# A change to a kernel

A Trainium2 kernel in Tile. Each change is traced through the code before it is run; then its result is given, and at the end why.

## The inputs

From the reference program:

~~~python
kernel_name = 'mk_seq_preln_d2_jaxref_r4_9938b0'
~~~

The reference program's inputs, by name, type and shape:

~~~text
L0_attn_x: float32 [4, 1024, 256]
L0_attn_W_qkv: float32 [256, 768]
L0_attn_W_out: float32 [256, 256]
L0_ffn_gate_w: float32 [256, 8]
L0_ffn_gate_b: float32 [8]
L0_ffn_rw1: float32 [8, 256, 512]
L0_ffn_rb1: float32 [8, 512]
L0_ffn_rw2: float32 [8, 256, 512]
L0_ffn_rb2: float32 [8, 512]
L0_ffn_rw3: float32 [8, 512, 256]
L0_ffn_rb3: float32 [8, 256]
L0_ffn_sw1: float32 [2, 256, 512]
L0_ffn_sb1: float32 [2, 512]
L0_ffn_sw2: float32 [2, 256, 512]
L0_ffn_sb2: float32 [2, 512]
L0_ffn_sw3: float32 [2, 512, 256]
L0_ffn_sb3: float32 [2, 256]
L1_attn_wq: float32 [256, 256]
L1_attn_bq: float32 [256]
L1_attn_wk: float32 [256, 256]
L1_attn_bk: float32 [256]
L1_attn_wv: float32 [256, 256]
L1_attn_bv: float32 [256]
L1_attn_wo: float32 [256, 256]
L1_attn_bo: float32 [256]
L1_attn_gamma: float32 [256]
L1_attn_beta: float32 [256]
L1_ffn_gate_w: float32 [256, 8]
L1_ffn_experts: float32 [8, 256, 256]
~~~

## The kernel

This version passes the check below. Parts that the changes do not touch are left out, as marked.

~~~python
from contextlib import ExitStack
import concourse.bass as bass
import concourse.tile as tile
from concourse import mybir
from concourse._compat import with_exitstack
from concourse.masks import make_identity
F32 = mybir.dt.float32
F32R = mybir.dt.float32r
BF16 = mybir.dt.bfloat16
I32 = mybir.dt.int32
U32 = mybir.dt.uint32
AF = mybir.ActivationFunctionType
ALU = mybir.AluOpType
AX = mybir.AxisListType
PSUM = bass.MemoryType.PSUM
P = 128
D = 256
NB = 4
S = 1024
# ... lines 20 to 24 left out
DH = 16
WIN = 64
E = 8
FF = 512
NF = FF // P
CAP = S // E
EPS = 1e-5
CLIP = 1e-6
NEG = -1e30
@with_exitstack
def two_layers(
# ... lines 36 to 57 left out
    bk: bass.AP,
# ... lines 59 to 67 left out
):
    nc = tc.nc
    mm = nc.tensor.matmul
    const = ctx.enter_context(tc.tile_pool(name="const", bufs=1))
    small = ctx.enter_context(tc.tile_pool(name="small", bufs=3))
# ... lines 73 to 75 left out
    def two_banks():
        return psa.tile([P, 1024], F32, tag="two", name="two")
# ... lines 78 to 81 left out
    def one_bank():
        turns.append(0)
        return acc_bank() if len(turns) % 2 else misc_bank()
    turns = []
    x_rows = x_in.rearrange("b s d -> (b s) d")
    out_rows = out.rearrange("b s d -> (b s) d")
# ... lines 88 to 92 left out
    ident = const.tile([P, P], F32, tag="ident", name="ident")
    make_identity(nc, ident)
    identb = const.tile([P, P], BF16, tag="identb", name="identb")
    make_identity(nc, identb)
# ... lines 97 to 100 left out
    nc.gpsimd.affine_select(
        out=dsel,
        in_=dsel,
        compare_op=ALU.not_equal,
        fill=1.0,
        base=-DH,
        pattern=[[-32, 4], [0, 32]],
        channel_multiplier=1,
    )
    minus_row = const.tile([P, 1], F32, tag="minus_row", name="minus_row")
    nc.vector.tensor_reduce(minus_row, dsel, AX.X, ALU.max, negate=True)
# ... lines 112 to 124 left out
    def normalise_steps(
        u: int, xnT, base: int, each=None, into=None, bank=one_bank
    ):
        for j in range(UT):
# ... lines 129 to 133 left out
            if each is not None:
                each(i, xn)
            tp = bank()
            for kc in range(2):
                nc.tensor.transpose(tp[:, kc * P : (kc + 1) * P], xn[:, kc * P : (kc + 1) * P], ident)
            nc.scalar.copy(
                xnT[:, :, (i - base) * P : (i - base + 1) * P],
# ... lines 141 to 143 left out
    with ExitStack() as lc:
        wpool = lc.enter_context(tc.tile_pool(name="a0_w", bufs=1))
        pool = lc.enter_context(tc.tile_pool(name="a0", bufs=2))
        ST = S // P
        WK = WIN + P
# ... lines 149 to 153 left out
        with tc.tile_pool(name="a0_raw", bufs=1) as rpool:
            for n in range(2):
# ... lines 156 to 159 left out
                )
                w_t = wpool.tile([P, 2, D], F32, name=f"wqk_t{n}")
                for kc in range(2):
                    for j in range(2):
                        half = slice(j * P, (j + 1) * P)
                        (nc.vector if j else nc.gpsimd).tensor_copy(
                            w_t[:, kc, half].rearrange("p (r g d) -> p g r d", r=4, d=DH),
                            w_raw[:, kc, half].rearrange("p (g r d) -> p g r d", r=4, d=DH),
                        )
# ... lines 169 to 184 stand in the diff
        nc.gpsimd.affine_select(
            out=spread.rearrange("p (r c) -> p r c", r=4)[:, :, :DH],
            in_=spread.rearrange("p (r c) -> p r c", r=4)[:, :, :DH],
            compare_op=ALU.not_equal, fill=1.0,
            base=0, pattern=[[-32, 4], [-1, DH]], channel_multiplier=1,
        )
        nc.vector.tensor_reduce(low_rows, spread, AX.X, ALU.max)
        q_buf, k_buf = [], []
        for n in range(2):
            q = wpool.tile([P, 4, S], F32, name=f"qT{n}")
            nc.gpsimd.memset(q[:, 1::2], 0.0)
            q_buf.append(q)
# ... lines 197 to 199 left out
            k_buf.append(k)
        vals = {}
        def project(u: int):
            b, uu = divmod(u, S // UN)
            ahead = list(range((u + 1) * UT, (u + 4) * UT)) if u in (1, 4) else []
            xnT = pool.tile([P, 2, UN], F32, tag="xnT", name="xnT_a0")
            yield from normalise_steps(u, xnT, u * UT, bank=misc_bank)
            cols = slice(uu * UN, (uu + 1) * UN)
            q, k = q_buf[b % 2], k_buf[b % 2]
            for n in range(2):
                for j in range(2):
                    ps = two_banks()[:, :UN]
                    for kc in range(2):
                        mm(
# ... lines 214 to 219 left out
                    if n:
# ... lines 221 to 224 left out
                        nc.scalar.copy(high, ps)
                    else:
                        high = q[:, 2 * j, cols]
                        nc.scalar.activation(high, ps, AF.Copy, scale=DH**-0.5)
                    for r in range(4):
                        nc.sync.dma_start(
                            out=(k if n else q)[32 * r : 32 * r + DH, 2 * j + 1, cols],
                            in_=high[32 * r + DH : 32 * r + 32],
# ... lines 233 to 237 left out
            for jp in range(UT // 2):
                ps = two_banks()
                for jj in range(2):
                    j = 2 * jp + jj
                    for kc in range(2):
                        mm(
# ... lines 244 to 249 left out
                for jj in range(2):
                    v = pool.tile([P, H, 32], F32, tag="v0", name="v0", bufs=11)
                    nc.gpsimd.memset(v[:, :, DH:], 1.0)
                    nc.vector.tensor_copy(
                        v[:, :, :DH],
                        ps[:, jj * 512 : jj * 512 + D].rearrange("p (h d) -> p h d", d=DH),
                    )
                    vals[u * UT + 2 * jp + jj] = v
                for t in ahead[:2]:
                    note(t)
                del ahead[:2]
                yield
            if u in (1, 4):
# ... lines 263 to 308 stand in the diff
            nc.tensor.transpose(ps[:H, :P], tops.pop(i).rearrange("p r g -> p (r g)"), ident)
            topT = small.tile([H, P], F32, tag="topT", name="topT")
            nc.vector.tensor_copy(topT, ps[:H, :P])
            for r in range(4):
                nc.sync.dma_start(
                    out=q_buf[b % 2][32 * r + DH : 32 * r + DH + 1, :, t * P : (t + 1) * P],
                    in_=topT[4 * r : 4 * r + 4, :],
                )
# ... lines 317 to 323 stand in the diff
            heads = pt.rearrange("p r g c -> p (r g) c")
            nc.gpsimd.affine_select(
                out=heads[:, :, :P], in_=heads[:, :, :P], compare_op=ALU.is_ge, fill=0.0,
                base=0, pattern=[[0, 8], [1, P]], channel_multiplier=-1,
            )
            nc.gpsimd.affine_select(
                out=heads[:, :, WIN:n], in_=heads[:, :, WIN:n], compare_op=ALU.is_ge, fill=0.0,
                base=-1, pattern=[[0, 8], [-1, n - WIN]], channel_multiplier=1,
            )
            return pt
        def sums(i: int, gp: int, pt, before, oT_ps):
            for gg in range(2):
                g = 2 * gp + gg
                for r in range(4):
                    mm(
                        oT_ps[32 * r : 32 * r + 32, g * P : (g + 1) * P],
                        lhsT=vals[i][:, 4 * g + r, :],
                        rhs=pt[:, r, gg, :P],
                        start=True,
                        stop=(before is None),
                        skip_group_check=True,
                    )
                if before is None:
                    continue
                for r in range(4):
                    mm(
                        oT_ps[32 * r : 32 * r + 32, g * P : g * P + WIN],
                        lhsT=vals[i - 1][:, 4 * g + r, :],
                        rhs=before[:, r, gg, P:],
                        start=False,
                        stop=True,
                        skip_group_check=True,
                    )
        def put_out(i: int, oT):
            ps = misc_bank()
            for g in range(4):
                nc.tensor.transpose(ps[:, g * P : (g + 1) * P], oT[:, g * P : (g + 1) * P], ident)
            by_head = ps.rearrange("p (h c) -> p h c", h=H)
            rec = small.tile([P, H, 1], F32, tag="rec0", name="rec0")
            nc.vector.reciprocal(rec[:, :, 0], by_head[:, :, DH])
            c = pool.tile([P, D], F32, tag="ctx", name="ctx0")
            nc.vector.tensor_tensor(
                c.rearrange("p (h d) -> p h d", h=H),
                by_head[:, :, :DH],
                rec.to_broadcast([P, H, DH]),
# ... lines 369 to 372 left out
            for kc in range(2):
                nc.tensor.transpose(ps[:, kc * P : (kc + 1) * P], c[:, kc * P : (kc + 1) * P], ident)
            cT = pool.tile([P, 2, P], F32, tag="cT", name="cT0")
            nc.scalar.copy(cT.rearrange("p k t -> p (k t)"), ps[:, :D])
            yield
            y_ps = misc_bank()
            for kc in range(2):
                mm(y_ps[:, :D], lhsT=cT[:, kc, :], rhs=wo_t[:, kc, :], start=(kc == 0), stop=(kc == 1))
# ... lines 381 to 384 left out
        def some(n: int):
            for _ in range(n):
                jobs = outs or between
                if jobs and next(jobs[0], jobs) is jobs:
# ... lines 389 to 398 left out
        for i in range(AHEAD):
            for gp in range(2):
                maxima(i, gp)
# ... lines 402 to 404 left out
        for i in range(NT + 1):
            if i % UT == 1:
# ... lines 407 to 409 left out
                between.clear()
# ... lines 411 to 415 left out
            for gp in range(2):
                if i < NT:
                    pts[i, gp] = weigh(i, gp)
                if i:
                    sums(
                        last, gp, pts[last, gp],
                        pts.get((last - 1, gp)) if last % ST else None, oT_ps,
                    )
                some(1)
                if m < NT:
                    maxima(m, gp)
                some(2 - gp)
# ... lines 428 to 430 left out
            if i:
                oT = work.tile([P, 512], F32, tag="oT", name="oT0", bufs=2)
                nc.scalar.copy(oT, oT_ps)
# ... lines 434 to 437 left out
    def paced(ins, other):
        tc.add_manual_dep(
            ins,
# ... lines 441 to 446 left out
    fdram = fc.enter_context(tc.tile_pool(name="f1_d", bufs=1, space=bass.MemoryType.DRAM))
    GB = 2
    GE = GB * E
    TB = S // P
    GT = GB * TB
# ... lines 452 to 454 left out
    nc.gpsimd.iota(expert_no_i, pattern=[[1, E]], base=0, channel_multiplier=0)
# ... lines 456 to 458 left out
    nc.vector.tensor_scalar(first_slot, expert_no, float(CAP), -1.0, ALU.mult, ALU.add)
    place1_i = fpool.tile([P, 1], I32, name="place1_i")
    nc.gpsimd.iota(place1_i, pattern=[[0, 1]], base=1, channel_multiplier=1)
# ... lines 462 to 465 left out
    y_d = [fdram.tile([E * CAP + 1, D], F32, name=f"y_d{b}") for b in range(NB)]
    rank_d = [fdram.tile([S * E, 1], F32, name=f"rank_d{b}") for b in range(GB)]
    none = fpool.tile([P, S * E // P], F32, name="none")
    nc.gpsimd.memset(none, 0.0)
    for b in range(GB):
        nc.gpsimd.dma_start(out=rank_d[b].rearrange("(p n) o -> p (n o)", p=P), in_=none)
    for b in range(NB):
        nc.gpsimd.dma_start(
            out=y_d[b][E * CAP :, :].rearrange("o (p n) -> (o p) n", p=4), in_=none[:4, :]
# ... lines 475 to 478 left out
    with ExitStack() as lc:
        wpool = ffn0.enter_context(tc.tile_pool(name="f0_w", bufs=1))
        spool = ffn0.enter_context(tc.tile_pool(name="f0_s", bufs=2))
# ... lines 482 to 515 left out
        nc.gpsimd.iota(down_i, pattern=[[-1, E]], base=E, channel_multiplier=0)
# ... lines 517 to 520 left out
        nc.gpsimd.affine_select(
            out=before_m, in_=before_m, compare_op=ALU.is_ge, fill=0.0,
            base=-1, pattern=[[1, P]], channel_multiplier=-1,
# ... lines 524 to 527 left out
        nc.gpsimd.iota(full_i, pattern=[[P, NT]], base=0, channel_multiplier=0)
# ... lines 529 to 655 left out
        first = load_expert(spool, sw1[0], sw2[0], sw3[0])
# ... lines 657 to 686 left out
        ps = one_bank()
        pos_ps = ps[:, : (NT + 1) * E].rearrange("p (i e) -> p i e", e=E)
        mm(
            pos_ps[:, :NT, :], lhsT=before_m, rhs=marks, start=True, stop=False,
            skip_group_check=True,
        )
        for i in range(NT):
            mm(
# ... lines 695 to 699 left out
                skip_group_check=True,
# ... lines 701 to 711 left out
        tiles = wpool.tile([P, 2, E], F32, name="tiles")
# ... lines 713 to 809 left out
        for t0, nt, n in order:
            cols = nt * P
            rows = slice(t0 * P, t0 * P + cols)
# ... lines 813 to 891 left out
    def gate_steps(i0: int, i1: int, bank, lag: int):
# ... lines 893 to 898 left out
        for t in range(i0, i1):
# ... lines 900 to 907 left out
            nc.gpsimd.dma_start(out=xn_d[t // TB][(t % TB) * P : (t % TB + 1) * P, :], in_=xn)
# ... lines 909 to 912 left out
        for j in range(0, i1 - i0, 2):
            pair = xns[j : j + 2]
            ps = bank()
            for h, xn in enumerate(pair):
                for kc in range(2):
                    c = (2 * h + kc) * P
                    nc.tensor.transpose(ps[:, c : c + P], xn[:, kc * P : (kc + 1) * P], ident)
            xT = gpool.tile([P, 4, P], F32, tag="xTg", name="xTg")
            n = 2 * len(pair)
            nc.scalar.copy(xT[:, :n, :].rearrange("p k t -> p (k t)"), ps[:, : n * P])
# ... lines 923 to 925 left out
        ps = bank()
        for j, xT in enumerate(xTs):
            for kc in range(2):
                mm(
# ... lines 930 to 943 left out
    def share_steps(g: int, bank, lag: int):
        mine = gates[:, g * GT : (g + 1) * GT, :]
        by_seq = mine.rearrange("p (b t) e -> p b t e", b=GB)
        for _ in range(8):
            part = small.tile([P, GB, E], F32, tag="part", name="part")
            nc.vector.tensor_reduce(part, by_seq.rearrange("p b t e -> p b e t"), AX.X, ALU.add)
            for _ in range(lag):
                yield 0
            ps = bank()
            mm(
                ps[:, :GE], lhsT=ones1, rhs=part.rearrange("p b e -> p (b e)"),
                start=True, stop=True,
            )
            rc = small.tile([P, GB, 1, E], F32, tag="rc", name="rc")
            nc.vector.reciprocal(rc[:, :, 0, :], ps[:, :GE].rearrange("p (b e) -> p b e", b=GB))
            nc.vector.tensor_tensor(by_seq, by_seq, rc.to_broadcast([P, GB, TB, E]), ALU.mult)
            rsum = small.tile([P, GT, 1], F32, tag="rsum", name="rsum")
            nc.vector.tensor_reduce(rsum[:, :, 0], mine, AX.X, ALU.add)
            nc.vector.reciprocal(rsum, rsum)
            nc.vector.tensor_tensor(mine, mine, rsum.to_broadcast([P, GT, E]), ALU.mult)
            yield 1
    last_xn = []
    def choose_steps(g: int, bank, chosen, after, parts: int = 1):
        by_tile = gpool.tile([P, TB, 2, GE], F32, tag="by_tile", name="by_tile", bufs=1)
        for n in range(2):
            nc.vector.tensor_copy(
                by_tile[:, :, n].rearrange("p t (b e) -> p t b e", b=GB),
                gates[:, g * GT : (g + 1) * GT, :].rearrange("p (b t) e -> p t b e", b=GB),
            )
        yield 0
        cur = gpool.tile([P, 4, S], F32, tag="cur", name="cur", bufs=1)
        for hf in range(2):
            ps = bank()
            for t in range(TB // 2):
                nc.tensor.transpose(
                    ps[:32, t * P : (t + 1) * P],
                    by_tile[:, hf * TB // 2 + t].rearrange("p n e -> p (n e)"),
                    ident,
                )
            nc.vector.tensor_copy(cur[:32, 0, hf * 512 : (hf + 1) * 512], ps[:32, :])
            yield 1
        top_v = gpool.tile([P, 4, 8], F32, tag="top_v", name="top_v", bufs=1)
        top_i = gpool.tile([P, 4, 8], U32, tag="top_i", name="top_i", bufs=1)
        top_f = gpool.tile([P, 4, 8], F32, tag="top_f", name="top_f", bufs=1)
        rounds = CAP // 8
        def of_round(k: int):
            return slice(32 * (k // 4), 32 * (k // 4) + 32), k % 4
        last = []
        def behind(do, *args, **kw):
            with ExitStack() as order:
                for ins in last:
                    order.enter_context(tc.issue_after(ins))
                last[:] = [do(*args, **kw).ins]
        for k in range(rounds):
# ... lines 998 to 1008 left out
            if (k + 1) % (rounds // parts):
                continue
            part = (k + 1) * parts // rounds - 1
            rows = slice(part * P // parts, (part + 1) * P // parts)
            for a in range(4):
                behind(
                    nc.vector.max_index,
                    out=top_i[rows, a, :], in_max=top_v[rows, a, :], in_values=cur[rows, a, :],
                )
                yield 0
            behind(nc.vector.tensor_copy, top_f[rows], top_i[rows])
            ps = bank()
            n = GE // parts
            for k0, top in enumerate((top_v, top_f)):
                for j in range(part * 4 // parts, (part + 1) * 4 // parts):
                    q = slice(32 * j, 32 * j + 32)
                    for h in range(parts):
                        row = 64 * h + 32 * (j % 2) if parts == 2 else 32 * j
                        with ExitStack() as order:
                            if part:
                                order.enter_context(tc.issue_after(newest["ranks"]))
                            mm(
                                ps[row : row + 32, k0 * n : (k0 + 1) * n],
                                lhsT=top[q].rearrange("p a i -> p (a i)"),
                                rhs=ident[q, 32 * j + h : 32 * j + GE : parts],
# ... lines 1034 to 1036 left out
            slot_gate = gpool.tile([P, n], F32, tag=f"slot_gate{part}", name="slot_gate", bufs=1)
            slot_tok = gpool.tile([P, n], F32, tag=f"slot_tok{part}", name="slot_tok", bufs=1)
            slot_row = gpool.tile([P, n], I32, tag=f"slot_row{part}", name="slot_row", bufs=1)
            nc.vector.tensor_copy(slot_tok, ps[:, n : 2 * n])
            nc.vector.tensor_copy(slot_row, slot_tok)
            nc.scalar.copy(slot_gate, ps[:, :n])
            chosen[g, part] = slot_gate, slot_tok, slot_row
            after()
            yield 1
    def take_rows(slots, columns, pool):
# ... lines 1047 to 1056 left out
        newest["rows"] = ga.ins
        return xgs
    def turned(xgs, pool):
        ps = one_bank()
        for h, xg in enumerate(xgs):
            for kc in range(2):
                c = (2 * h + kc) * P
                nc.tensor.transpose(ps[:, c : c + P], xg[:, kc * P : (kc + 1) * P], ident)
        xgT = pool.tile([P, 4, P], F32, tag="xgT", name="xgT", bufs=3)
        nc.scalar.copy(xgT.rearrange("p k t -> p (k t)"), ps)
        return xgT
    def experts_on(g: int, xgs, pool, w_all):
        slot_gate = chosen[g, 0][0]
        def product(m: int, xgT):
            ps = two_banks()
            for h in range(2):
                for kc in range(2):
                    mm(
                        ps[:, h * D : (h + 1) * D],
                        lhsT=xgT[:, 2 * h + kc, :],
                        rhs=w_all[:, (2 * m + h) % E, kc, :],
                        start=(kc == 0),
                        stop=(kc == 1),
                    )
            for h in range(2):
                b, e = divmod(2 * m + h, E)
                yg = pool.tile([P, D], F32, tag="yg", name="yg", bufs=4)
                nc.scalar.activation(
# ... lines 1085 to 1091 stand in the diff
                xgT = turned(xgs[2 * m : 2 * m + 2], pool)
            if m:
                product(m - 1, last)
            last = xgT
    def half_experts(g: int, part: int, m: int, xgs, pool, w_all):
        slot_gate = chosen[g, part][0]
        with ExitStack() as order:
            if part:
                order.enter_context(tc.issue_after(newest["ranks"]))
            xgT = turned(xgs, pool)
        ps = two_banks()
        for c in range(2):
            for kc in range(2):
                for h in range(2):
                    half = slice(64 * h, 64 * h + 64)
                    mm(
                        ps[half, c * D : (c + 1) * D],
                        lhsT=xgT[:, 2 * c + kc, half],
                        rhs=w_all[:, (2 * (m + c) + h) % E, kc, :],
                        start=(kc == 0),
                        stop=(kc == 1),
                    )
        for c in range(2):
            b = (m + c) // (E // 2)
            yg = pool.tile([P, D], F32, tag="yg", name="yg", bufs=4)
            nc.scalar.activation(
                yg, ps[:, c * D : (c + 1) * D], AF.Copy, scale=slot_gate[:, m + c : m + c + 1]
# ... lines 1119 to 1127 stand in the diff
        key = t3("key")
        nc.vector.tensor_scalar(key, rank, float(E), None, ALU.mult)
        nc.vector.tensor_tensor(key, key, expert_no.to_broadcast([P, n, E]), ALU.add)
        best = t3("best", 1)
        nc.vector.tensor_reduce(best[:, :, 0], key, AX.X, ALU.max)
        nc.vector.tensor_tensor(key, key, best.to_broadcast([P, n, E]), ALU.is_equal)
        nc.vector.tensor_tensor(rank, rank, first_slot.to_broadcast([P, n, E]), ALU.add)
        nc.vector.tensor_tensor(key, key, rank, ALU.mult)
        taken = t3("taken", 1)[:, :, 0]
        nc.vector.tensor_scalar(taken, best[:, :, 0], E - 0.5, None, ALU.is_gt)
        src_f = t3("src_f", 1)[:, :, 0]
        nc.vector.tensor_reduce(src_f, key, AX.X, ALU.add)
        nc.vector.scalar_tensor_tensor(
            src_f, src_f, -float(E * CAP), taken, ALU.add, ALU.mult
        )
        nc.vector.tensor_scalar(src_f, src_f, float(E * CAP), None, ALU.add)
# ... lines 1144 to 1152 stand in the diff
            in_=y_d[b][:, :],
# ... lines 1154 to 1160 stand in the diff
            nc.sync.dma_start(
                out=rank[:, b * TB : (b + 1) * TB, :],
                in_=rank_d[b].rearrange("(t p e) o -> p t (e o)", p=P, e=E),
            )
        return rank
    chosen = {}
    with ExitStack() as lc:
        wpool = lc.enter_context(tc.tile_pool(name="a1_w", bufs=1, side="right"))
        apool = lc.enter_context(tc.tile_pool(name="a1_e", bufs=2, side="right"))
# ... lines 1170 to 1178 left out
        for n, w in enumerate((wq, wk)):
# ... lines 1180 to 1182 left out
            nc.vector.tensor_scalar(
                w_t.rearrange("p k (d c) -> p k d c", c=H),
                w_raw.rearrange("p k (c d) -> p k d c", d=DH),
                1.0 if n else DH**-0.5, None, ALU.mult,
# ... lines 1187 to 1189 left out
        for n, b in enumerate((bq, bk)):
# ... lines 1191 to 1194 left out
        ps = one_bank()
        nc.tensor.transpose(ps[:, :4], b_raw, ident[:4, :4])
        b_col = wpool.tile([P, 4], F32, name="b1_col")
        nc.vector.tensor_copy(b_col, ps[:, :4])
        nc.vector.tensor_scalar(b_col[:, :2], b_col[:, :2], DH**-0.5, None, ALU.mult)
        bv_b = wpool.tile([P, 1, 8, DH], F32, name="bv_b")
        for c2 in range(2):
            nc.sync.dma_start(
                out=bv_b[64 * c2 : 64 * c2 + 64, 0],
                in_=bv.rearrange("(k c d) -> c k d", c=2, d=DH)[c2].partition_broadcast(64),
            )
        HR = 4 * DH
        q_ring, k_ring, top_ring = [], [], []
        def rings(wpool, pairs: int, tops: int):
# ... lines 1209 to 1212 left out
            for _ in range(tops):
# ... lines 1214 to 1217 left out
        minus = wpool.tile([P, P], F32R, name="minus")
        nc.vector.memset(minus.bitcast(F32), 0.0)
        for hh in range(2):
            nc.vector.memset(minus[HR * hh : HR * hh + 2].bitcast(F32), -1.0)
        halves, vals, normed = {}, {}, {}
        newest = {}
        def project(u: int):
            xnT = normed[u] = apool.tile([P, 2, UN], F32, tag="xnT", name="xnT_a1", bufs=1)
            for jp in range(UT // 2):
# ... lines 1227 to 1236 left out
                for kc in range(2):
                    for j, xn in enumerate(xns):
                        c = (2 * kc + j) * P
                        nc.tensor.transpose(ps[:, c : c + P], xn[:, kc * P : (kc + 1) * P], ident)
                nc.scalar.copy(
# ... lines 1242 to 1245 left out
            for n, w_t in enumerate(wqk_t):
                ps = two_banks()
                for g in range(2):
                    for kc in range(2):
                        mm(
# ... lines 1251 to 1265 left out
                d = dram.tile([HU, 2, DH, H, HN], F32, tag=f"halves{n}", name=f"halves{n}")
# ... lines 1267 to 1274 left out
        def values(u: int):
            xnT = normed.pop(u)
            v_t = pool.tile([P, HU, 8, 32], F32, tag="v_t", name="v_t")
            nc.gpsimd.memset(v_t.rearrange("p h k c -> p (h k) c")[:, :, DH:], 1.0)
            for hq in range(HU // 4):
                ps = misc_bank()
                for hh in range(4):
                    t0 = (4 * hq + hh) * HN
                    for kc in range(2):
                        for c2 in range(2):
                            mm(
                                ps[64 * c2 : 64 * c2 + 64, hh * P : (hh + 1) * P],
                                lhsT=xnT[:, kc, t0 : t0 + HN],
                                rhs=wv_t[:, kc].rearrange("p (k c d) -> p c k d", c=2, d=DH)[:, c2],
# ... lines 1289 to 1291 left out
                nc.vector.tensor_tensor(
                    v_t[:, 4 * hq : 4 * hq + 4, :, :DH],
                    ps.rearrange("p (h k d) -> p h k d", k=8, d=DH),
                    bv_b.to_broadcast([P, 4, 8, DH]),
# ... lines 1296 to 1299 left out
        def load(p: int):
            u, i = divmod(p, UT)
            q_st, k_st = q_ring[p % RING].bitcast(F32), k_ring[p % RING].bitcast(F32)
            for hh in range(2):
# ... lines 1304 to 1306 left out
                for m in range(2):
                    row = HR * hh + 2 * DH * m
                    nc.sync.dma_start(out=q_st[row : row + 2 * DH], in_=q_d)
                    for row in (row, row + DH):
                        nc.sync.dma_start(
                            out=k_st[row : row + DH], in_=k_d[DH * m : DH * m + DH]
                        )
        def maxima(p: int, j: int, kk: int, tops):
            q_st, k_st = q_ring[p % RING], k_ring[p % RING]
            sc = two_banks().rearrange("p (h c) -> p h c", h=2)
            for hh in range(2):
                rows = slice(HR * hh, HR * hh + HR)
                mm(
                    sc[:, hh],
                    lhsT=q_st[rows, j * P : (j + 1) * P],
                    rhs=k_st[rows, kk * 512 : (kk + 1) * 512],
# ... lines 1323 to 1325 left out
            newest["vector"] = nc.vector.tensor_reduce(tops[:, :, j, kk], sc, AX.X, ALU.max).ins
        def max_rows(p: int, tops):
            top = small.tile([P, 2 * 8], F32, tag="top", name="top")
            nc.vector.tensor_reduce(
                top, tops.rearrange("p h j k -> p (h j) k"), AX.X, ALU.max
            )
            ps = misc_bank()
            nc.tensor.transpose(ps[:16, :P], top, ident)
            split = small.tile([16, 2, P], F32R, tag="top_split", name="top_split")
            nc.scalar.copy(split[:, 0, :], ps[:16, :P])
# ... lines 1336 to 1348 left out
        def scores(p: int, k: int, rp: int):
# ... lines 1350 to 1352 left out
            for top in range(2):
                for hh in range(2):
                    rows = slice(HR * hh, HR * hh + HR)
# ... lines 1356 to 1365 left out
        def sums(p: int, k: int, hh: int, pts, oT_ps):
            n = 2 * p + hh
            for r in range(4):
                newest["tensor"] = mm(
# ... lines 1370 to 1374 left out
                    skip_group_check=True,
# ... lines 1376 to 1460 left out
            at = gpool.tile([P, GB, E], F32, tag="at", name="at", bufs=1)
# ... lines 1462 to 1501 left out
        def maxima_step(m: int, kk: int):
# ... lines 1503 to 1505 left out
            if j == 0 and kk == 0:
                top_parts[p] = small.tile([P, 2, KT, 2], F32, tag="tops", name="tops")
# ... lines 1508 to 1510 left out
        pools = {"yr": f0pool}
        landing, whole = [], []
        def fetch(i: int, k: int, behind=None):
            yr = pools["yr"].tile([P, D], F32, tag="yr0", name="yr0", bufs=6)
            ga = nc.gpsimd.indirect_dma_start(
                out=yr[:, :],
# ... lines 1517 to 1520 left out
            if behind is not None:
                paced(ga.ins, behind)
            landing.append((i, k, yr))
        def take(lag: int):
            while len(landing) > lag:
                i, k, yr = landing.pop(0)
                nc.vector.scalar_tensor_tensor(
                    x_t[i], yr, weight[k][:, i, :], x_t[i], ALU.mult, ALU.add
# ... lines 1529 to 1535 left out
        def fetches():
            note_some()
            yield 0
            for i, k in to_fetch:
                fetch(i, k, newest["scalar"])
# ... lines 1541 to 1583 left out
        gpool = fc.enter_context(tc.tile_pool(name="f1", bufs=2))
# ... lines 1585 to 1590 left out
        for n, a in enumerate((gamma, beta, bo)):
# ... lines 1592 to 1600 left out
        pools["yr"] = pool
        aside.append(fetches())
        before, oT_ps = None, None
        for s in range(NP * KT + 1):
            p, k = divmod(s, KT)
# ... lines 1606 to 1618 left out
            for half in range(2):
# ... lines 1620 to 1622 left out
                if s:
                    sums(*divmod(s - 1, KT), half, before, oT_ps)
                some(half == 0 and k % 4 == 0)
            before = pts
            if k == 0 and s:
                oT = work.tile([P, 4, 2, HN], F32, tag="oT", name="oT1", bufs=2)
                nc.scalar.copy(
# ... lines 1630 to 1637 left out
    with ExitStack() as lc:
        wpool = lc.enter_context(tc.tile_pool(name="f2_w", bufs=1))
# ... lines 1640 to 1643 left out
        paced(
            nc.gpsimd.iota(place_i, pattern=[[1, S]], base=0, channel_multiplier=0).ins, last_xn[0]
# ... lines 1646 to 1650 left out
        for h in range(2):
            slot_i = wpool.tile([P, 2, E // 2], I32, name=f"slot_i{h}")
            nc.gpsimd.iota(
                slot_i, pattern=[[64, 2], [0, E // 2]], base=1 - 64 * h, channel_multiplier=1
            )
            half = slice(64 * h, 64 * h + 64)
            for part in range(2):
                nc.gpsimd.tensor_scalar(
                    slot_col.rearrange("p n m e -> p n (m e)")[half, part, h :: E + 2],
                    slot_i[half, part, :], 0.5 + 0.5 * part, None, ALU.mult,
                )
        RB = 32 * (GB - 1) + E
        sums_to = wpool.tile([RB, 1 + S], F32, name="sums_to")
        nc.gpsimd.memset(sums_to, 0.0)
        nc.gpsimd.memset(sums_to[:, 0:1], -0.5 * (64 * 65 // 2))
        minus = wpool.tile([RB, RB], F32, name="minus")
        nc.gpsimd.tensor_scalar(minus, ident[:RB, :RB], -1.0, None, ALU.mult)
# ... lines 1668 to 1670 left out
        columns = [(n // E, n) for n in range(GE)]
        xgs0 = take_rows(chosen[0, 0], columns, pool)
        run(share_steps(1, one_bank, 0))
        ready = []
        choose = choose_steps(1, one_bank, chosen, lambda: ready.append(0), 2)
        for _ in range(4):
            next(choose)
        experts_on(0, xgs0, pool, w_all)
        for _ in range(8):
            next(choose)
        src_row = sources(read_ranks(), GT)
        rest = iter([(b, t) for b in range(GB) for t in range(TB)])
        def some_back(n: int):
# ... lines 1684 to 1690 stand in the diff
            tok = chosen[1, part][1][:, m : m + 1]
            hot = pool.tile([P, S], BF16, tag="hot", name="hot", bufs=3)
            if part:
                nc.vector.tensor_scalar(hot, place, tok, None, ALU.is_equal)
            else:
                nc.scalar.activation(hot, place, AF.Sign, bias=half_less[:, m : m + 1])
            b, mb = divmod(m, E // 2)
            for hf in range(2):
                newest["ranks"] = mm(
# ... lines 1700 to 1706 stand in the diff
        while not ready:
            next(choose)
        half_less = wpool.tile([P, E], F32, name="half_less")
        nc.vector.tensor_scalar(half_less, chosen[1, 0][1], -1.0, 0.5, ALU.mult, ALU.add)
        xgs = take_rows(chosen[1, 0], columns, pool)
        for m in range(0, E, 2):
            half_experts(1, 0, m, xgs[m : m + 2], pool, w_all)
            for c in range(2):
                ranks_of(0, m + c)
# ... lines 1716 to 1730 stand in the diff
        some_back(2)
        src_rows = []
        for b in range(GB):
            for m in range(b * E // 2, (b + 1) * E // 2, 2):
                for c in range(2):
                    ranks_of(1, m + c)
                half_experts(1, 1, m, xgs[m : m + 2], pool, w_all)
            mine = slice(32 * b, 32 * b + E)
            rankT = pool.tile([P, S], F32, tag="rankT", name="rankT")
            nc.scalar.copy(rankT[mine], rank_ps[mine, :])
            ps = one_bank()
            for t in range(TB):
                nc.tensor.transpose(
                    ps[:, t * E : (t + 1) * E], rankT[mine, t * P : (t + 1) * P],
# ... lines 1745 to 1756 stand in the diff
    "L0_ffn_rw1", "L0_ffn_rb1", "L0_ffn_rw2", "L0_ffn_rb2", "L0_ffn_rw3", "L0_ffn_rb3",
    "L0_ffn_sw1", "L0_ffn_sb1", "L0_ffn_sw2", "L0_ffn_sb2", "L0_ffn_sw3", "L0_ffn_sb3",
    "L1_attn_wq", "L1_attn_bq", "L1_attn_wk", "L1_attn_bk", "L1_attn_wv", "L1_attn_bv",
    "L1_attn_wo", "L1_attn_bo", "L1_attn_gamma", "L1_attn_beta",
    "L1_ffn_gate_w", "L1_ffn_experts",
]
_OUTS = [((NB, S, D), "float32")]
def kernel(**inputs):
    import numpy as _np
# ... lines 1766 to 1775 left out
    for i, (shape, dtype) in enumerate(_OUTS):
# ... lines 1777 to 1783 left out
~~~

## The check

Each version is built for the chip and then run in the instruction-level simulator with its race detector on. The run must end, and the outputs must be finite and agree with the reference within bounds. A version can fail by a data race, a semaphore race, a deadlock, NaN or inf, wrong values, a read of memory that it has not written, or a refusal by the build. The simulator fills memory that was never written with NaN and refuses most reads of bytes that still belong to an earlier tile. Tile gives a tile its slot at its first write; tiles of one tag take their slots in the order in which the code first writes them, while other ready work may be reordered; a deadlock over slots is found when the kernel is built.

## Change 1, to the kernel above

~~~diff
--- before.py
+++ after.py
@@ -169,16 +169,16 @@
                 wqk_t.append(w_t)
         wo_t = wpool.tile([P, 2, D], F32, name="wo0_t")
         nc.scalar.dma_start(out=wo_t, in_=w_out.rearrange("(k p) e -> p k e", p=P))
-        mask_q = wpool.tile([P, 2, WK], BF16, name="mask_q")
+        mask_q = wpool.tile([P, 2, P], BF16, name="mask_q")
         nc.gpsimd.memset(mask_q, 0.0)
-        nc.gpsimd.affine_select(
-            out=mask_q, in_=mask_q, compare_op=ALU.is_ge, fill=NEG,
-            base=-1, pattern=[[0, 2], [1, WK]], channel_multiplier=-1,
-        )
-        nc.gpsimd.affine_select(
-            out=mask_q, in_=mask_q, compare_op=ALU.is_ge, fill=NEG,
-            base=WIN, pattern=[[0, 2], [-1, WK]], channel_multiplier=1,
-        )
+        for h in range(2):
+            for base, sign in ((-1, 1), (WIN, -1)):
+                rows = slice(WIN * h, WIN * h + WIN)
+                nc.gpsimd.affine_select(
+                    out=mask_q[rows], in_=mask_q[rows], compare_op=ALU.is_ge, fill=NEG,
+                    base=base, pattern=[[0, 2], [sign, P]], channel_multiplier=-sign,
+                )
+        nc.gpsimd.memset(mask_q[:WIN, 1, :WIN], NEG)
         low_rows = wpool.tile([P, 1], F32, name="low_rows")
         spread = wpool.tile([P, P], F32, name="spread")
         nc.gpsimd.memset(spread, 0.0)
@@ -263,46 +263,65 @@
                 for t in ahead:
                     note(t)
                 roots((u + 1) * UT, (u + 4) * UT)
-        def products(mask, lo: int, n: int, gp: int, left, l0: int, right, r0: int):
+        def products(n: int, gp: int, i: int):
+            b, t = divmod(i, ST)
             scs = [two_banks(), two_banks()]
-            banks = [scs[r // 2][:, (r % 2) * 512 : (r % 2) * 512 + 2 * WK] for r in range(4)]
-            parts = [bk.rearrange("p (g c) -> p g c", g=2)[:, :, lo : lo + n] for bk in banks]
-            if mask is not None:
-                for part in parts:
-                    mm(
-                        part, lhsT=identb, rhs=mask[:, :, lo : lo + n], start=True, stop=False,
-                        skip_group_check=True,
-                    )
-            rows = 32 if mask is None else DH
             for gg in range(2):
                 g = 2 * gp + gg
                 for r in range(4):
+                    rows = slice(32 * r, 32 * r + 32)
+                    c = (r % 2) * 512 + gg * WK
                     mm(
-                        parts[r][:, gg, :],
-                        lhsT=left[32 * r : 32 * r + rows, g, l0 : l0 + P],
-                        rhs=right[32 * r : 32 * r + rows, g, r0 : r0 + n],
-                        start=(mask is None and gg == 0),
+                        scs[r // 2][:, c : c + n],
+                        lhsT=k_buf[b % 2][rows, g, t * P : t * P + P],
+                        rhs=q_buf[b % 2][rows, g, t * P : t * P + n],
+                        start=(gg == 0),
                         stop=(gg == 1),
                         skip_group_check=True,
                     )
             return [
                 sc.rearrange("p (r c) -> p r c", r=2)[:, :, : 2 * WK].rearrange(
                     "p r (g c) -> p r g c", g=2
-                )[:, :, :, lo : lo + n]
+                )[:, :, :, :n]
                 for sc in scs
             ]
         tops = {}
         def maxima(i: int, gp: int):
             b, t = divmod(i, ST)
-            lo = 0 if t else WIN
             q, k = q_buf[b % 2], k_buf[b % 2]
-            scs = products(mask_q, lo, WK - lo, gp, q, t * P, k, t * P - WIN + lo)
+            scs = [two_banks(), two_banks()]
+            for gg in range(2):
+                g = 2 * gp + gg
+                for h in range(2):
+                    first = (t - 1) * P + WIN * (h + 1)
+                    for r in range(4):
+                        bank = scs[r // 2][WIN * h : WIN * h + WIN]
+                        c = (r % 2) * 512 + gg * P
+                        for c0, n, key in (
+                            [(c, P, first)] if first >= 0 else [(c, WIN, 0), (c + WIN, WIN, 0)]
+                        ):
+                            mm(
+                                bank[:, c0 : c0 + n],
+                                lhsT=q[32 * r : 32 * r + DH, g, t * P + WIN * h : t * P + WIN * h + WIN],
+                                rhs=k[32 * r : 32 * r + DH, g, key : key + n],
+                                start=(gg == 0 and c0 == c),
+                                stop=(gg == 1),
+                                skip_group_check=True,
+                            )
             if gp == 0:
                 tops[i] = small.tile([P, 4, 4], F32, tag="top0", name="top0")
+            mask = mask_q[:, 1:] if t == 0 else mask_q[:, :1]
+            masked = pool.tile([P, 4, 2, P], F32, tag="masked", name="masked")
             for ab in range(2):
-                nc.vector.tensor_reduce(
-                    tops[i][:, 2 * ab : 2 * ab + 2, 2 * gp : 2 * gp + 2], scs[ab], AX.X, ALU.max
-                )
+                nc.vector.tensor_tensor(
+                    masked[:, 2 * ab : 2 * ab + 2],
+                    scs[ab].rearrange("p (r c) -> p r c", r=2)[:, :, : 2 * P].rearrange(
+                        "p r (g c) -> p r g c", g=2
+                    ),
+                    mask.rearrange("p (o g) c -> p o g c", o=1).to_broadcast([P, 2, 2, P]),
+                    ALU.add,
+                )
+            nc.vector.tensor_reduce(tops[i][:, :, 2 * gp : 2 * gp + 2], masked, AX.X, ALU.max)
         def put_maxima(i: int):
             b, t = divmod(i, ST)
             ps = misc_bank()
@@ -317,7 +336,7 @@
         def weigh(i: int, gp: int):
             b, t = divmod(i, ST)
             n = WK if t < ST - 1 else P
-            scs = products(None, 0, n, gp, k_buf[b % 2], t * P, q_buf[b % 2], t * P)
+            scs = products(n, gp, i)
             pt = pool.tile([P, 4, 2, WK], F32, tag=f"pT{gp}", name=f"pT{gp}", bufs=3)
             for ab in range(2):
                 nc.scalar.activation(pt[:, 2 * ab : 2 * ab + 2, :, :n], scs[ab], AF.Exp)
@@ -1085,7 +1104,7 @@
                     yg, ps[:, h * D : (h + 1) * D], AF.Copy,
                     scale=slot_gate[:, 2 * m + h : 2 * m + h + 1],
                 )
-                nc.scalar.dma_start(out=y_d[g * GB + b][e * CAP : (e + 1) * CAP, :], in_=yg)
+                nc.sync.dma_start(out=y_d[g * GB + b][e * CAP : (e + 1) * CAP, :], in_=yg)
         last = None
         for m in range(GE // 2 + 1):
             if m < GE // 2:
@@ -1119,9 +1138,9 @@
             )
             for h in range(2):
                 row = ((2 * (m + c) + h) % E) * CAP + 64 * part
-                nc.scalar.dma_start(
+                newest["outputs"] = nc.sync.dma_start(
                     out=y_d[g * GB + b][row : row + 64, :], in_=yg[64 * h : 64 * h + 64, :]
-                )
+                ).ins
     def sources(rank, n: int):
         def t3(name, e=E):
             return gpool.tile([P, GT, e], F32, tag=name, name=name, bufs=2)[:, :n]
@@ -1144,9 +1163,10 @@
         src_row = gpool.tile([P, GT], I32, tag="src_row", name="src_row", bufs=2)[:, :n]
         newest["numbers"] = nc.vector.tensor_copy(src_row, src_f).ins
         return src_row
-    def back(b: int, t: int, src_row, n: int, adder, queue, rows):
+    taken = []
+    def back(b: int, t: int, src_row, n: int, adder, rows):
         i = b * TB + t
-        yr = rows.tile([P, D], F32, tag="yr", name="yr", bufs=16)
+        yr = rows.tile([P, D], F32, tag=f"yr{b // GB}", name="yr", bufs=16)
         nc.gpsimd.indirect_dma_start(
             out=yr[:, :],
             out_offset=None,
@@ -1154,7 +1174,12 @@
             in_offset=bass.IndirectOffsetOnAxis(ap=src_row[:, n : n + 1], axis=0),
         )
         adder.tensor_tensor(yr, yr, x_t[i], ALU.add)
-        queue.dma_start(out=out_rows[i * P : (i + 1) * P, :], in_=yr)
+        taken.append((i, yr))
+    def put_taken():
+        with tc.issue_after(newest["outputs"]):
+            for i, yr in taken:
+                nc.sync.dma_start(out=out_rows[i * P : (i + 1) * P, :], in_=yr)
+        taken.clear()
     def read_ranks():
         rank = gpool.tile([P, GT, E], F32, tag="rank", name="rank", bufs=1)
         for b in range(GB):
@@ -1684,7 +1709,7 @@
             with tc.issue_after(newest["rows"]):
                 for _ in range(n):
                     b, t = next(rest)
-                    back(b, t, src_row, b * TB + t, nc.gpsimd, nc.sync, pool)
+                    back(b, t, src_row, b * TB + t, nc.gpsimd, pool)
         columns = [(GB + m // (E // 2), m) for m in range(E)]
         rank_ps = two_banks()
         def ranks_of(part: int, m: int):
@@ -1700,7 +1725,7 @@
                     rank_ps[32 * b : 32 * b + E, hf * 512 : (hf + 1) * 512],
                     lhsT=slot_col[:, part, mb, :],
                     rhs=hot[:, hf * 512 : (hf + 1) * 512],
-                    start=(part == 0 and mb == 0),
+                    start=(mb == 0),
                     stop=(mb == E // 2 - 1),
                 ).ins
         some_back(7)
@@ -1716,15 +1741,21 @@
             next(choose)
         for b in range(GB):
             nc.scalar.copy(sums_to[32 * b : 32 * b + E, 1:], rank_ps[32 * b : 32 * b + E, :])
-        for hf in range(2):
-            for k, one in enumerate((ident, minus)):
-                mm(
-                    rank_ps[:RB, hf * 512 : (hf + 1) * 512],
-                    lhsT=one[:RB, :RB],
-                    rhs=sums_to[:, hf * 512 + 1 - k : (hf + 1) * 512 + 1 - k],
-                    start=(k == 0),
-                    stop=False,
-                )
+        ps = one_bank()
+        for b in range(GB):
+            mine = slice(32 * b, 32 * b + E)
+            for t in range(TB):
+                for k, one in enumerate((ident, minus)):
+                    mm(
+                        ps[:, (b * TB + t) * E : (b * TB + t + 1) * E],
+                        lhsT=sums_to[mine, t * P + 1 - k : (t + 1) * P + 1 - k],
+                        rhs=one[mine, mine],
+                        start=(k == 0),
+                        stop=(k == 1),
+                    )
+        rank_half = gpool.tile([P, GT, E], F32, tag="rank_half", name="rank_half", bufs=1)
+        nc.scalar.copy(rank_half.rearrange("p n e -> p (n e)"), ps[:, : GT * E])
+        put_taken()
         some_back(7)
         run(choose)
         xgs = take_rows(chosen[1, 1], columns, pool)
@@ -1745,12 +1776,16 @@
                     ident[mine, mine],
                 )
             rank = gpool.tile([P, TB, E], F32, tag="rank1", name="rank1")
-            nc.scalar.copy(rank.rearrange("p n e -> p (n e)"), ps[:, : TB * E])
+            nc.vector.tensor_tensor(
+                rank.rearrange("p n e -> p (n e)"), ps[:, : TB * E],
+                rank_half[:, b * TB : (b + 1) * TB].rearrange("p n e -> p (n e)"), ALU.add,
+            )
             src_rows.append(sources(rank, TB))
         with tc.issue_after(newest["numbers"]):
             for b in range(GB):
                 for t in range(TB):
-                    back(GB + b, t, src_rows[b], t, nc.vector, nc.sync, pool)
+                    back(GB + b, t, src_rows[b], t, nc.vector, pool)
+        put_taken()
 _INS = [
     "L0_attn_x", "L0_attn_W_qkv", "L0_attn_W_out",
     "L0_ffn_gate_w", "L0_ffn_gate_b",
~~~

### Trace

1. The hunks, in order.
- H1: `mask_q` becomes [P, 2, P] bf16, selected per 64-row half, plus one memset.
- H2: `products` loses the mask matmul and serves only `weigh`. `maxima` gets its own matmuls into two `two_banks` tiles, a new SBUF tile `masked` [P,4,2,P] fp32, two vector adds and one reduce.
- H3: `weigh` calls `products(n, gp, i)`.
- H4, H5: `y_d` stores move from the scalar queue to the sync queue; `newest["outputs"]` is recorded.
- H6, H7: `back` uses tags `yr0` and `yr1`, 16 slots each, and defers its store to `put_taken`.
- H8: the call in `some_back` drops the queue argument.
- H9: `ranks_of` starts at `mb == 0` in both parts.
- H10: the difference of `sums_to` becomes 32 matmuls into one `one_bank`, copied to `rank_half`; `put_taken()` follows.
- H11: `rank` becomes PSUM plus `rank_half`; a last `put_taken()`.

2. H1. Does the half at partitions 64..127 get the right mask? The selects keep `base + sign*c - sign*ch >= 0`, that is c >= ch+1 and c <= ch+64. Query row p = 64h+p' reads keys from `first = (t-1)*P + WIN*(h+1)`, so key = tP + 64h - 64 + c. The old window, query-63..query, maps to c in p'+1..p'+64, which needs ch relative to the slice. The passing code gives no sliced example: for `slot_i` it runs iota over all partitions and slices afterwards. The Trainium skill does not say which index `affine_select` uses. With an absolute index, half 1 would keep c >= 65+p', a subset of the window that is empty for row 127. That row's maximum would be -1e30 and its exponent would overflow. This stays open as a risk.

3. H2, `maxima` at t = 0. For h = 0, `first = -64`, so two pieces are issued, (c, 64, key 0) and (c+64, 64, key 0). The memset blanks columns 0..63 of `mask_q[:WIN, 1]`, and columns 64..p'+64 are keys 0..p', which is causal. For h = 1, `first = 0`, one piece. At t = 3, first is 320 and 384. At t = 7, h = 1, keys 896..1023 end at S. Bounds hold.

4. H2, written-bits. Each r owns a bank: `scs[r // 2]`, column (r%2)*512. Half h covers quadrants 2h and 2h+1. The Trainium skill, PSUM — Partial Sum Buffer, states that a starting matmul clears the bits of its bank only on the quadrants it writes, and that a non-starting one overwrites where the bit is clear. So gg = 0 starts at c, and the later pieces at c+64 and c+128 overwrite fresh columns. Columns 0..255 of each bank are written on all 128 partitions before the add reads `[:, :, : 2 * P]`. Each bank sees one row tile, rows 32r..32r+16, so no two row tiles share a bank here. The add has one PSUM input and one SBUF input, which is legal. `masked` is fully written by the two adds before the reduce.

5. H2/H3, `products`. Columns are (r%2)*512 + gg*192, n = 192 or 128, ending at most at 384 within the bank. lhsT is k and rhs is q over 32 rows, with start at gg = 0. This equals the old `mask is None` path term by term.

6. H4, H5. `yg` to `y_d` is fp32 to fp32, a plain copy, legal on the sync queue. `y_d` is a pool tile, so Tile orders the gathers after the stores on either queue.

7. H6, H7, slots. The global `taken` does not clash with the local `taken` in `sources`. `newest["outputs"]` is set by `half_experts(1, 0, ...)` before the first `put_taken`. Tag `yr0` takes 7+7+2 = 16 tiles in 16 slots, and `yr1` takes GB*TB = 16 in 16. No tile waits for a slot, so the deferred stores close no cycle. The first `put_taken` stores 7 tiles and the last stores 9+16 = 25, 32 in all. The tag `yr0` in `fetch` uses `pools["yr"]` of an earlier scope; the definition of this `pool` is left out. SBUF grows by 16 KiB per partition here; the total cannot be formed.

8. H9. Part 0 is unchanged. Part 1 now starts afresh at mb = 0 for each b, in quadrant b of bank hf, writing 8 partitions. The copies into `sums_to` read `rank_ps` first, ordered by Tile. `rankT[mine]` reads only those 8 rows. Values are part-1 ranks alone, completed in H11.

9. H10, values. Out[token, e] = sums_to[32b+e, tP+1+j] - sums_to[32b+e, tP+j], the old difference transposed. `minus[mine, mine]` at b = 1 is rows and columns 32..39, inside RB = 40. Each pair starts, then accumulates on its own columns before the next start clears bits; finished pairs keep their data. Columns 0..127 are all written before the copy of `ps[:, : GT * E]`.

10. H10, row tiles. Do two row tiles write one bank? For b = 0, `lhsT=sums_to[mine, ...]` starts at partition 0; for b = 1 at partition 32, each with 8 rows. Those are row tiles 0 and 32. Both write `ps`, allocated once above the b loop, on all 128 partitions: columns 0..63, then 64..127 of the same bank. The last b = 0 matmul (t = 7, k = 1, columns 56..63) is directly followed by the first b = 1 matmul (columns 64..71). The columns are disjoint, so no data dependency separates them. The Trainium skill, PSUM — Partial Sum Buffer, states that different row tiles must not access one bank at once, that software must synchronise them, and that two such writes raise the collision error. Tile gives two TensorE instructions queue order only, which does not cover different row tiles. The passing code respects this: the transposes of `rankT[mine]` take `ps = one_bank()` inside the b loop. The old block used K = 40 from partition 0, a single tile. The part-ed matmuls in `choose_steps` write disjoint partitions, which differs from this case. Nothing printed closes it: an unordered PSUM bank conflict.

11. H11. One PSUM input, one SBUF input, shapes [P, 64] each, `rank_half` written before. The sum is linear and matches the old accumulation.

12. Weighing. Step 10 is a conflict present in the instruction stream regardless of data, at the b = 0 to b = 1 boundary. Step 2 would come earlier, as NaN, but depends on unstated semantics, and the code is consistent with a slice-relative index. An SBUF refusal from step 7 is possible but unquantified. The forecast is a data race: a PSUM bank conflict on `ps` between row tiles 0 and 32.

Verdict before the run: it fails with a data race (chance of passing: 33 in 100).

### Result

The version failed with a data race.

~~~text
PsumBankConflict: PSUM bank conflict (core 0): PE WRITE(misc_21762) and the earlier PE WRITE(misc_21762) both use PSUM bank 6, partitions 0-31, and nothing orders them: the earlier instruction is PE instruction #10953 and engine PE is only synchronized with PE instructions through #10933. PSUM collision: two Tensor Engine matmuls from different row tiles (stationary operands at SBUF partitions 0 and 32, tiling mode 32x128) write the same PSUM bank quadrant (partitions 0-127 and 0-127) without ordering. The PE array runs different row tiles of one tiling mode concurrently; on trn2 this is NRT error 1004 (PSUM_COLLISION) at 4 or more fp32 columns per matmul and silently wrong sums at 1-2 columns.
Prior Instruction I-21778 :  PE Matmult out=[dt.float32@misc_21762_set+56:[[512, 128], [1, 8]]] in=[dt.float32@minus_21186_set:[[40, 8], [1, 8]], dt.float32@sums_to_21183_set+896:[[1025, 8], [1, 128]]] start_tensor_calc=False stop_tensor_calc=True tile_size=(32, 128) tile_position=(0, 0) 
Current Instruction I-21779 :  PE Matmult wait:S[Activation_49]>=1302 out=[dt.float32@misc_21762_set+64:[[512, 128], [1, 8]]] in=[dt.float32@ident_134_set+4128:[[128, 8], [1, 8]], dt.float32@sums_to_21183_set+32801:[[1025, 8], [1, 128]]] start_tensor_calc=True stop_tensor_calc=False tile_size=(32, 128) tile_position=(32, 0) 
~~~

## Trying a fix

Step 10 found this: `misc_21762` is the single `ps`, I-21778 is its last `minus` product (columns 56 to 63, row tile 0), I-21779 the first `ident` product for b = 1 (columns 64 to 71, row tile 32). Reading all `RB` rows puts both on one row tile.

~~~diff
--- before.py
+++ after.py
@@ -1749,6 +1749,6 @@
                     mm(
                         ps[:, (b * TB + t) * E : (b * TB + t + 1) * E],
-                        lhsT=sums_to[mine, t * P + 1 - k : (t + 1) * P + 1 - k],
-                        rhs=one[mine, mine],
+                        lhsT=sums_to[:, t * P + 1 - k : (t + 1) * P + 1 - k],
+                        rhs=one[:RB, mine],
                         start=(k == 0),
                         stop=(k == 1),
~~~

Both operands now start at partition 0 with 40 rows for either b, so queue order suffices for all 32 matmuls. Columns `mine` of `ident` or `minus` pick rows 32b to 32b+7 of `sums_to`; the other rows meet zeros and are finite from its memsets. Shapes, banks and tile turns stay as they were. The main risk is a later fault in code that the stopped run never reached, such as the deferred stores or the final values. Chance of passing: 84 in 100.

The patched version passed the check.

The run confirms that with both values of b reading partitions 0 to 39 the check passes, H10's deferred block included; the patched version was not run on a chip. This cures the fault: a single row tile writes `ps`, for which queue order is enough. It gives up the 8-row operands, since each product now contracts 40 rows, and with them any overlap of the two row tiles. So the try's remark that shapes stay holds for the outputs only. Its remark that the other rows are finite from the memsets holds for rows 8 to 31; the 8 rows of the other b hold, past column 0, values copied from `rank_ps`, which are finite too and also meet zeros. The later `rankT` transposes take one bank per b and need no mending.

## Why change 1 failed

The rule is in the message and in the Trainium skill, PSUM — Partial Sum Buffer: different row tiles must not write the same 32-partition quadrant of one bank at once, and software must synchronise them. Before the change the block used `one[:RB, :RB]` from partition 0, a single row tile. A chip would be harmed too: at 8 fp32 columns per matmul, skill and message agree on error 1004 when the two overlap.

The trace in hindsight. Step 10 decided it, naming the exact pair of matmuls. One remark in step 2 is false: with an absolute index half 1 would keep c in 65+p'..127, which are keys after the query and lie outside the window p'+1..p'+64, not a subset of it. Row 127 would still be empty, and the verdict did not rest on this remark. Step 2's doubt over `affine_select` concerned an index that the printed code leaves open; the patched version keeps those `mask_q` lines and passes, so the feared NaN does not arise in the simulator, which settles nothing about the chip. Step 7 calls `taken` global, but it is a local name of `two_layers`; that it does not clash with the `taken` inside `sources` is true. Step 7 also rested on left-out lines for `pool` and the SBUF total; the failing version built and ran, so neither a space refusal nor a slot deadlock occurred. Step 10's remark on `choose_steps` holds on the printed lines: the outputs are `ps[row : row + 32, ...]`, and `row` differs for each `j` and `h` of one `ps`.

To carry over. When a change adds matmuls whose operands start at different 32-partition offsets, such as `slice(32 * b, 32 * b + E)`, check whether their outputs share a 32-partition quadrant of one bank. Where they do and the matmuls are of one tiling mode, give each offset its own PSUM tile, let all of them read from one start partition with zeros against the unwanted rows, or make the later matmul wait until the earlier one has completed. Disjoint columns of one bank do not separate them.
